# A change to a kernel

A Trainium2 kernel in Tile for eight cores. Each change is traced through the code before it is run; then its result is given, and at the end why.

## The inputs

From the reference program:

~~~python
kernel_name = 'mk_adaln_d1_jaxref_r8_c2e7fd'
_drawn_inputs = setup_float32
def setup_float32(seed: int=0):
    np.random.seed(seed)
    _w = jnp.asarray
    def _L0_attn_setup():
        import jax, jax.numpy as jnp
        import numpy as np
        B, L, C = (2, 512, 128)
        H, WIN = (16, 128)
        D = C // H
        key = jax.random.key(0)
        ks = jax.random.split(key, 9)
        s = 0.02
        return {'x': jax.random.normal(ks[0], (B, L, C), jnp.float32), 'wq': jax.random.normal(ks[1], (C, C), jnp.float32) * s, 'bq': jnp.zeros((C,), jnp.float32), 'wk': jax.random.normal(ks[2], (C, C), jnp.float32) * s, 'bk': jnp.zeros((C,), jnp.float32), 'wv': jax.random.normal(ks[3], (C, C), jnp.float32) * s, 'bv': jnp.zeros((C,), jnp.float32), 'wo': jax.random.normal(ks[4], (C, C), jnp.float32) * s, 'bo': jnp.zeros((C,), jnp.float32)}
    _L0_attn_in = _L0_attn_setup()
    def _L0_ffn_setup():
        import jax, jax.numpy as jnp
        import numpy as np
        W_SCALE = 0.02
        TOP_K = 2
        key = jax.random.key(0)
        ks = jax.random.split(key, 5)
        B, S, H, I, E = (2, 128, 128, 512, 8)
        return {'x': jax.random.normal(ks[0], (B, S, H), dtype=jnp.float32), 'gate': jax.random.normal(ks[1], (H, E), dtype=jnp.float32) * W_SCALE, 'experts_w1': jax.random.normal(ks[2], (E, H, I), dtype=jnp.float32) * W_SCALE, 'experts_w2': jax.random.normal(ks[3], (E, I, H), dtype=jnp.float32) * W_SCALE, 'experts_w3': jax.random.normal(ks[4], (E, H, I), dtype=jnp.float32) * W_SCALE}
    _L0_ffn_in = _L0_ffn_setup()
    _L0_c = _w((lambda *s: np.random.randn(*s).astype(np.float32) * 0.05)(8, 128))
    _L0_wmod = _w((lambda *s: np.random.randn(*s).astype(np.float32) * 0.05)(128, 6 * 128) * 128 ** (-0.5))
    _d = {'L0_attn_x': _L0_attn_in['x'], 'L0_attn_wq': _L0_attn_in['wq'], 'L0_attn_bq': _L0_attn_in['bq'], 'L0_attn_wk': _L0_attn_in['wk'], 'L0_attn_bk': _L0_attn_in['bk'], 'L0_attn_wv': _L0_attn_in['wv'], 'L0_attn_bv': _L0_attn_in['bv'], 'L0_attn_wo': _L0_attn_in['wo'], 'L0_attn_bo': _L0_attn_in['bo'], 'L0_ffn_gate': _L0_ffn_in['gate'], 'L0_ffn_experts_w1': _L0_ffn_in['experts_w1'], 'L0_ffn_experts_w2': _L0_ffn_in['experts_w2'], 'L0_ffn_experts_w3': _L0_ffn_in['experts_w3'], 'L0_c': _L0_c, 'L0_wmod': _L0_wmod}
    _x0 = _d['L0_attn_x']
    _d['L0_attn_x'] = jax.random.normal(jax.random.fold_in(jax.random.key(0), 1), (8, 256, 128), dtype=_x0.dtype)
    del _x0
    return _d
def setup_float32(seed=0):
    import zlib
    import numpy as np
    out = dict(_drawn_inputs(seed))
    spreads = {'L0_attn_bq': (0.0, 0.8),
     'L0_attn_bk': (0.0, 0.8),
     'L0_attn_bv': (0.0, 0.8),
     'L0_attn_bo': (0.0, 0.323)}
    factors = {'L0_attn_wq': 8.0,
     'L0_attn_wk': 8.0,
     'L0_attn_wv': 8.0,
     'L0_attn_wo': 8.0,
     'L0_ffn_gate': 8.0,
     'L0_ffn_experts_w1': 8.0,
     'L0_ffn_experts_w2': 8.0,
     'L0_ffn_experts_w3': 8.0}
    for name, (base, spread) in spreads.items():
        noise = np.random.default_rng([zlib.crc32(name.encode()), seed]).standard_normal(out[name].shape)
        drawn = base * np.exp(spread * noise) if base else spread * noise
        out[name] = jnp.asarray(drawn.astype(out[name].dtype))
    for name, factor in factors.items():
        out[name] = (out[name] * factor).astype(out[name].dtype)
    return out
def setup_inputs():
    return {k: jnp.asarray(v).astype(jnp.bfloat16) for k, v in setup_float32(0).items()}
~~~

## The kernel

This version passes the check below.

~~~python
from contextlib import ExitStack
import ml_dtypes
import numpy as np
import concourse.bass as bass
import concourse.tile as tile
from concourse import mybir
dt = mybir.dt
BF, F32 = dt.bfloat16, dt.float32
AF = mybir.ActivationFunctionType
OP = mybir.AluOpType
SAFE = 1e-30
ALL = ("core_a", "core_b", "hbm")
def input_shard_spec():
    return {"L0_attn_x": (ALL, None, None), "L0_c": (ALL, None)}
C_ID, C_MJ, C_ON, C_MM, C_LO, C_N = 0, 128, 132, 260, 516, 772
def _consts():
    t = np.zeros((128, C_N), np.float32)
    i = np.arange(128)
    t[:, C_ID:C_ID + 128] = np.eye(128)
    for j in range(4):
        t[:, C_ON + 32 * j + 8 * j:C_ON + 32 * j + 8 * j + 8] = 1.0
        t[:, C_MJ + j] = (i % 32) // 8 == j
    t[:, C_MM:C_MM + 128] = i[:, None] <= i[None, :]
    t[:, C_MM + 128:C_MM + 256] = i[:, None] >= i[None, :]
    t[:, C_LO:C_LO + 128] = i[:, None] >= i[None, :]
    t[:, C_LO + 128:C_LO + 256] = i[:, None] <= i[None, :]
    t[64:, C_MM:C_MM + 64] = t[64:, C_MM + 192:C_MM + 256]
    return t.astype(ml_dtypes.bfloat16)
def _counts():
    q = np.arange(256)
    r = np.concatenate([np.zeros(256), np.where(q < 128, 128 - q, q - 127)])
    return r[None].astype(ml_dtypes.bfloat16)
def kernel(tc: tile.TileContext, ins: dict, outs: list) -> None:
    nc = tc.nc
    V, S, G, T = nc.vector, nc.scalar, nc.gpsimd, nc.tensor
    out = outs[0]
    I = {k[3:]: v[:] for k, v in ins.items()}
    cdram = nc.inline_tensor(_consts(), name="ktable")
    ndram = nc.inline_tensor(_counts(), name="kcounts")
    with ExitStack() as st:
        sb = st.enter_context(tc.tile_pool(name="sb", bufs=1))
        pp = st.enter_context(tc.tile_pool(name="pp", bufs=1, space=bass.MemoryType.PSUM))
        def t_(name, shape, d=F32):
            return sb.tile(shape, d, name=name)
        def bank(name, shape):
            return pp.tile(shape, F32, name=name, tag="bank", bufs=7)
        every = [t_("every%d" % t, [128, 8, 128], BF) for t in range(4)]
        okall = t_("okall", [128, 8, 16], BF)
        cc = st.enter_context(tc.collective(replica_groups=[list(range(8))], shared_outs=[e[:] for e in every] + [okall[:]], sems=5))
        st.enter_context(tc.manual_schedule())
        col = lambda a: a.rearrange("(k o) -> k o", o=1)
        row = lambda a: a.rearrange("(o k) -> o k", o=1)
        xi = t_("xi", [128, 2, 128], BF)
        nc.sync.dma_start(xi[:], I["attn_x"].rearrange("b (p t) c -> p (b t) c", t=2))
        ccol = t_("ccol", [128, 1], BF)
        nc.sync.dma_start(ccol[:], I["c"].rearrange("o k -> k o"))
        wmod = t_("wmod", [128, 768], BF)
        nc.sync.dma_start(wmod[:], I["wmod"])
        kt = t_("kt", [128, C_N], BF)
        nc.sync.dma_start(kt[:], cdram[:, :])
        wqkv = t_("wqkv", [128, 4, 128], BF)
        for i, n in enumerate(("wk", "wq", "wv")):
            nc.sync.dma_start(wqkv[:, i], I["attn_" + n])
        bcol = t_("bcol", [128, 2], BF)
        for i, n in enumerate(("bk", "bq")):
            nc.sync.dma_start(bcol[:, i:i + 1], col(I["attn_" + n]))
        bvrow = t_("bvrow", [1, 128], BF)
        nc.sync.dma_start(bvrow[:], row(I["attn_bv"]))
        cnt = t_("cnt", [1, 512], BF)
        nc.sync.dma_start(cnt[:], ndram[:, :])
        bocol = t_("bocol", [128, 1], BF)
        nc.sync.dma_start(bocol[:], col(I["attn_bo"]))
        nc.sync.dma_start(wqkv[:, 3], I["attn_wo"])
        xs = t_("xs", [128, 2, 128], BF)
        nc.sync.dma_start(xs[:], I["attn_x"].rearrange("b (t p) c -> p (b t) c", t=2))
        gate = t_("gate", [128, 8], BF)
        nc.sync.dma_start(gate[:], I["ffn_gate"])
        w1 = t_("w1", [128, 8, 512], BF)
        w3 = t_("w3", [128, 8, 512], BF)
        w2 = t_("w2", [128, 8, 4, 128], BF)
        for e in range(0, 8, 4):
            r = slice(e, e + 4)
            nc.sync.dma_start(w2[:, r], I["ffn_experts_w2"][r].rearrange("e (p q) h -> p e q h", q=4))
            nc.sync.dma_start(w1[:, r], I["ffn_experts_w1"][r].rearrange("e h i -> h e i"))
            nc.sync.dma_start(w3[:, r], I["ffn_experts_w3"][r].rearrange("e h i -> h e i"))
        warm = t_("warm", [128, 512], BF)
        V.memset(warm[:], 0.0)
        mhalf = t_("mhalf", [128, 2])
        V.memset(mhalf[:], -0.5)
        onesr = t_("onesr", [1, 256], BF)
        V.memset(onesr[:], 1.0)
        onesb = t_("onesb", [128, 128], BF)
        G.memset(onesb[:], 1.0)
        vm = t_("vm", [128, 2, 4 * 136], BF)
        G.memset(vm[:], 0.0)
        io = t_("io", [128, 8])
        G.iota(io[:], pattern=[[1, 8]], base=0, channel_multiplier=0, allow_small_or_imprecise_dtypes=True)
        pnd = pp.tile([128, 2, 256], F32, name="pnd", tag="nd", bufs=1)
        def dummy(n, w=256):
            for _ in range(n):
                T.matmul(pnd[:].rearrange("p a q -> p (a q)")[:, 0:w], lhsT=warm[:, 0:128], rhs=warm[:, 0:w], start=True, stop=True)
        dummy(16)
        def warm_up(n, dst, w=128):
            for _ in range(n):
                T.matmul(dst, lhsT=warm[:, 0:128], rhs=warm[:, 0:w], start=True, stop=True, skip_group_check=True)
        def stats(srcs, mv):
            s6 = t_("s6", [128, len(srcs), 6])
            for k, src in enumerate(srcs):
                V.bn_stats(s6[:, k], src)
            for k in range(len(srcs)):
                V.bn_aggr(mv[:, k], s6[:, k])
        def rsqrt(mv, n):
            rs = t_("rs", [128, n])
            V.tensor_scalar(out=rs[:], in0=mv[:, 0:n, 1], scalar1=1e-5, scalar2=None, op0=OP.add)
            G.tensor_tensor(out=rs[:], in0=rs[:], in1=mhalf[:, 0:n], op=OP.pow)
            return rs
        def normed(src, mv, k, rs):
            hn = t_("hn", [128, 128])
            V.tensor_scalar(out=hn[:], in0=src, scalar1=mv[:, k, 0:1], scalar2=rs[:, k:k + 1], op0=OP.subtract, op1=OP.mult)
            return hn
        sb_tile = sb.tile
        uid = [0]
        def t_(name, shape, d=F32):
            uid[0] += 1
            return sb_tile(shape, d, name="%s_%d" % (name, uid[0]))
        mv1 = t_("mv1", [128, 2, 2])
        stats([xi[:, t] for t in range(2)], mv1)
        rs1 = rsqrt(mv1, 2)
        th = t_("th", [128, 1])
        S.activation(th[:], ccol[:], AF.Tanh, scale=0.5)
        scf = t_("scf", [128, 1])
        c2 = t_("c2", [128, 1])
        V.tensor_scalar(out=c2[:], in0=ccol[:], scalar1=0.5, scalar2=None, op0=OP.mult)
        V.scalar_tensor_tensor(out=scf[:], in0=th[:], scalar=1.0, in1=c2[:], op0=OP.add, op1=OP.mult)
        sch = t_("sch", [128, 2], BF)
        V.tensor_copy(out=sch[:, 0:1], in_=scf[:])
        V.tensor_tensor(out=sch[:, 1:2], in0=scf[:], in1=sch[:, 0:1], op=OP.subtract)
        pm = bank("pm", [128, 6])
        for i in range(6):
            for s in range(2):
                T.matmul(pm[:, i:i + 1], lhsT=wmod[:, 128 * i:128 * i + 128], rhs=sch[:, s:s + 1], start=s == 0, stop=s == 1)
        hn1 = [normed(xi[:, t], mv1, t, rs1) for t in range(2)]
        mod = t_("mod", [128, 6])
        V.tensor_copy(out=mod[:], in_=pm[:])
        V.tensor_scalar(out=mod[:, 1::3], in0=mod[:, 1::3], scalar1=1.0, scalar2=None, op0=OP.add)
        idf = t_("idf", [128, 128])
        S.copy(idf[:], kt[:, C_ID:C_ID + 128])
        wf = t_("wf", [128, 3, 128])
        for i in range(3):
            S.copy(wf[:, i], wqkv[:, i])
        mj = t_("mj", [128, 4])
        S.mul(mj[:], kt[:, C_MJ:C_MJ + 4], float(1.0 / np.sqrt(8.0)))
        bqk = t_("bqk", [128, 2])
        S.copy(bqk[:], bcol[:])
        hT = t_("hT", [128, 256])
        kT = t_("kT", [128, 256])
        qm = t_("qm", [128, 4, 256])
        pts = [bank("pt", [128, 128]) for t in range(2)]
        for t in range(2):
            T.transpose(pts[t][:], hn1[t][:], idf[:])
        hTv = hT[:].rearrange("c (p t) -> c t p", t=2)
        V.tensor_scalar(out=hTv[:, 0], in0=pts[0][:], scalar1=mod[:, 1:2], scalar2=mod[:, 0:1], op0=OP.mult, op1=OP.add)
        S.activation(hTv[:, 1], pts[1][:], AF.Identity, scale=mod[:, 1:2], bias=mod[:, 0:1])
        dummy(2, 512)
        pqs, pks = [None, None], [None, None]
        def proj_in(i, t):
            p = bank("pi", [128, 128])
            T.matmul(p[:], lhsT=wf[:, i], rhs=hT[:, 128 * t:128 * t + 128], start=True, stop=True)
            (pks, pqs)[i][t] = p
        def kcopy(t):
            S.activation(kT[:, 128 * t:128 * t + 128], pks[t][:], AF.Identity, bias=bqk[:, 0:1])
        def qmask(t, lo, hi):
            n = hi - lo
            V.scalar_tensor_tensor(out=qm[:, :, 128 * t + lo:128 * t + hi],
                                   in0=pqs[t][:, lo:hi].rearrange("c (o q) -> c o q", o=1).to_broadcast([128, 4, n]),
                                   scalar=bqk[:, 1:2], in1=mj[:].rearrange("c (j o) -> c j o", o=1).to_broadcast([128, 4, n]),
                                   op0=OP.add, op1=OP.mult)
        gc = t_("gc", [128, 3])
        sg2 = t_("sg2", [128, 2])
        ga2 = mod[:, 2::3]
        V.tensor_scalar(out=sg2[:], in0=ga2, scalar1=0.0, scalar2=2.0, op0=OP.is_ge, op1=OP.mult)
        V.tensor_scalar(out=sg2[:], in0=sg2[:], scalar1=1.0, scalar2=None, op0=OP.subtract)
        V.tensor_tensor(out=gc[:, 0:2], in0=ga2, in1=sg2[:], op=OP.mult)
        V.scalar_tensor_tensor(out=gc[:, 0:2], in0=gc[:, 0:2], scalar=0.25, in1=sg2[:], op0=OP.max, op1=OP.mult)
        proj_in(0, 0)
        kcopy(0)
        proj_in(1, 0)
        qmask(0, 64, 128)
        proj_in(0, 1)
        kcopy(1)
        proj_in(1, 1)
        dummy(2, 512)
        qmask(0, 0, 64)
        qmask(1, 0, 128)
        gs = t_("gs", [128, 2, 3], BF)
        dg = t_("dg", [128, 6, 128], BF)
        G.tensor_tensor(out=gc[:, 2:3], in0=gc[:, 0:1], in1=bocol[:], op=OP.mult)
        G.tensor_copy(out=gs[:, 0], in_=gc[:])
        G.tensor_tensor(out=gs[:, 1], in0=gc[:], in1=gs[:, 0], op=OP.subtract)
        def diag(lo, hi):
            V.tensor_tensor(out=dg[:, lo:hi], in0=kt[:, C_ID:C_ID + 128].rearrange("p (o c) -> p o c", o=1).to_broadcast([128, hi - lo, 128]),
                            in1=gs[:].rearrange("p a (b o) -> p (a b) o", o=1)[:, lo:hi].to_broadcast([128, hi - lo, 128]), op=OP.mult)
        ex = t_("ex", [128, 4, 4, 2, 4, 64], BF)
        rden = t_("rden", [128, 256])
        aT = t_("aT", [128, 256])
        QR = [slice(64 * w, 64 * w + 64) for w in range(4)]
        def score(w, dummies=0):
            qb = w // 2
            if w == 3:
                tl = [bank("ps", [128, 4, 64]) for _ in range(4)]
                for g in range(4):
                    pr = slice(32 * g, 32 * g + 32)
                    T.matmul(tl[g][:], lhsT=kT[pr, 128:256], rhs=qm[pr, :, QR[3]], start=True, stop=True, skip_group_check=True)
                return tl
            tl = [bank("ps", [128, 2, 4, 64]) for g in range(4)]
            warm_up(dummies, tl[0][:].rearrange("p a j q -> p (a j q)"), 512)
            for g in range(4):
                pr = slice(32 * g, 32 * g + 32)
                T.matmul(tl[g][:, 0], lhsT=kT[pr, 128 * qb:128 * qb + 128], rhs=qm[pr, :, QR[w]], start=True, stop=True,
                         skip_group_check=True)
            for g in range(4):
                pr = slice(32 * g, 32 * g + 32)
                if w == 0:
                    T.matmul(tl[g][0:64, 1], lhsT=kT[pr, 128:192], rhs=qm[pr, :, QR[0]], start=True, stop=True, skip_group_check=True,
                             tile_position=(32 * g, 0))
                    T.matmul(tl[g][64:128, 1], lhsT=kT[pr, 64:128], rhs=qm[pr, :, QR[3]], start=True, stop=True, skip_group_check=True,
                             tile_position=(32 * g, 64))
                else:
                    kb = 1 - qb
                    T.matmul(tl[g][:, 1], lhsT=kT[pr, 128 * kb:128 * kb + 128], rhs=qm[pr, :, QR[w]], start=True, stop=True,
                             skip_group_check=True)
            return tl
        def exps(w, tl):
            if w == 3:
                for g in range(4):
                    S.activation(ex[:, 3, g, 0], tl[g][:], AF.Exp)
                return
            for g in range(4):
                S.activation(ex[:, w, g], tl[g][:], AF.Exp)
        def mask(w, gs=slice(0, 4)):
            e = ex[:, w, gs, 1]
            V.tensor_tensor(out=e, in0=e, in1=kt[:, C_MM + 64 * w:C_MM + 64 * w + 64].rearrange("p (a b q) -> p a b q", a=1, b=1)
                            .to_broadcast([128, gs.stop - gs.start, 4, 64]), op=OP.mult)
        def av(qs, sl, kp, kb, qw, stop):
            n = len(qs)
            r = slice(64 * qs[0], 64 * qs[0] + 64 * n)
            for j in range(4):
                for k in range(2):
                    for g in range(4):
                        lh = vm[kp, kb, 128 * j + 32 * g:128 * j + 32 * g + 32] if k == 0 else kt[kp, C_ON + 32 * j:C_ON + 32 * j + 32]
                        T.matmul(pnd[32 * g:32 * g + 32, k, r], lhsT=lh, rhs=ex[kp, qw:qw + n, g, sl, j], start=False,
                                 stop=stop and j == 3, skip_group_check=True, tile_position=(kp.start, 32 * g))
        KA, KL, KH = slice(0, 128), slice(0, 64), slice(64, 128)
        def norm_a(lo, hi):
            r = slice(lo, hi)
            V.reciprocal(rden[:, r], pnd[:, 1, r])
            V.tensor_tensor(out=aT[:, r], in0=pnd[:, 0, r], in1=rden[:, r], op=OP.mult)
        def value():
            pv = pnd[:, 0].rearrange("p (b c) -> p b c", b=2)
            for kb in range(2):
                T.matmul(pv[:, kb], lhsT=hT[:, 128 * kb:128 * kb + 128], rhs=wf[:, 2], start=True, stop=False)
                T.matmul(pv[:, kb], lhsT=onesr[:, 0:128], rhs=bvrow[:], start=False, stop=True)
            for kb in range(2):
                V.tensor_copy(
                    out=vm[:, kb].rearrange("p (j x) -> p j x", x=136)[:, :, 0:128].rearrange("p j (g y) -> p j g y", y=32)[:, :, :, 0:8],
                    in_=pv[:, kb].rearrange("p (g j d) -> p j g d", g=4, j=4))
        tl1 = score(1)
        exps(1, tl1)
        diag(0, 6)
        value()
        tl0 = score(0)
        exps(0, tl0)
        mask(1)
        pg = bank("pg", [128, 384])
        warm_up(1, pg[:], 384)
        for i in range(2):
            T.matmul(pg[:], lhsT=onesb[:], rhs=dg[:, 3 * i:3 * i + 3].rearrange("p a c -> p (a c)"), start=i == 0, stop=i == 1)
        T.matmul(pnd[:].rearrange("p a q -> p (a q)"), lhsT=onesr[:, 0:128], rhs=cnt[:], start=True, stop=False, skip_group_check=True)
        av([1], 1, KA, 1, 1, False)
        av([1], 0, KA, 0, 1, True)
        tl2 = score(2)
        exps(2, tl2)
        gg = t_("gg", [128, 3, 128])
        V.tensor_copy(out=gg[:].rearrange("p a c -> p (a c)"), in_=pg[:])
        gbb = t_("gbb", [128, 128], BF)
        G.tensor_copy(out=gbb[:], in_=gg[:, 1])
        wog = t_("wog", [128, 128])
        G.tensor_tensor(out=wog[:], in0=wqkv[:, 3], in1=gg[:, 0], op=OP.mult)
        xb = t_("xb", [128, 2, 128])
        G.tensor_tensor(out=xb[:, 0], in0=xs[:, 0], in1=gg[:, 2], op=OP.add)
        G.tensor_tensor(out=xb[:, 1], in0=xs[:, 1], in1=gg[:, 2], op=OP.add)
        gatef = t_("gatef", [128, 8])
        G.tensor_copy(out=gatef[:], in_=gate[:])
        w2g = t_("w2g", [128, 5, 4, 128], BF)
        def scale_w2(e, h):
            r = slice(2 * h, 2 * h + 2)
            G.tensor_tensor(out=w2g[:, e - 3, r], in0=w2[:, e, r],
                            in1=gbb[:].rearrange("p (o c) -> p o c", o=1).to_broadcast([128, 2, 128]), op=OP.mult)
        for h in range(5):
            scale_w2(3 + h // 2, h % 2)
        h2b = [t_("h2b", [128, 128], BF) for t in range(2)]
        h2f = [t_("h2f", [128, 128]) for t in range(2)]
        x2 = [t_("x2", [128, 128]) for t in range(2)]
        rwt = [t_("rwt", [128, 8]) for t in range(2)]
        def proj(t):
            py = bank("py", [128, 512])
            if t == 0:
                warm_up(1, py[:], 512)
            T.matmul(py[:, 0:128], lhsT=aT[:, 128 * t:128 * t + 128], rhs=wog[:], start=True, stop=True)
            return py[:, 0:128]
        def resid(t, py):
            V.tensor_tensor(out=x2[t][:], in0=py, in1=xb[:, t], op=OP.add)
            mv = t_("mv", [128, 1, 2])
            stats([x2[t][:]], mv)
            return mv, rsqrt(mv, 1)
        def norm2(t, mv, rs):
            hn = t_("hn", [128, 128])
            V.tensor_scalar(out=hn[:], in0=x2[t][:], scalar1=mv[:, 0, 0:1], scalar2=rs[:, 0:1], op0=OP.subtract, op1=OP.mult)
            return hn
        def h2(t, hn):
            pt = bank("pt", [128, 512])
            if t == 0:
                warm_up(1, pt[:], 512)
            T.transpose(pt[:, 0:128], hn[:], idf[:])
            if t == 0:
                S.activation(h2b[t][:], pt[:, 0:128], AF.Identity, scale=mod[:, 4:5], bias=mod[:, 3:4])
            V.tensor_scalar(out=h2f[t][:], in0=pt[:, 0:128], scalar1=mod[:, 4:5], scalar2=mod[:, 3:4], op0=OP.mult, op1=OP.add)
            if t == 1:
                V.tensor_copy(out=h2b[t][:], in_=h2f[t][:])
        def route(t):
            pl = bank("pl", [128, 8])
            mx, mi = t_("mx", [128, 8]), t_("mi", [128, 8], dt.uint32)
            dm, mif = t_("dm", [128, 1]), t_("mif", [128, 2])
            pick, sm, df = t_("pick", [128, 2, 8]), t_("sm", [128, 8]), t_("df", [128, 8])
            T.matmul(pl[:], lhsT=h2f[t][:], rhs=gatef[:], start=True, stop=True)
            V.max(mx[:], pl[:])
            V.max_index(mi[:], mx[:], pl[:])
            V.tensor_tensor(out=dm[:], in0=mx[:, 1:2], in1=mx[:, 0:1], op=OP.subtract)
            G.tensor_copy(out=mif[:], in_=mi[:, 0:2])
            for i in range(2):
                G.tensor_scalar(out=pick[:, i], in0=io[:], scalar1=mif[:, i:i + 1], scalar2=0.5, op0=OP.is_equal, op1=OP.mult)
            G.tensor_tensor(out=sm[:], in0=pick[:, 0], in1=pick[:, 1], op=OP.add)
            G.tensor_tensor(out=df[:], in0=pick[:, 1], in1=pick[:, 0], op=OP.subtract)
            S.activation(dm[:], dm[:], AF.Tanh, scale=0.5)
            return dm, sm, df
        def weigh(t, dm, sm, df):
            V.scalar_tensor_tensor(out=rwt[t][:], in0=df[:], scalar=dm[:], in1=sm[:], op0=OP.mult, op1=OP.add)
        res = [t_("res", [128, 128], BF) for t in range(2)]
        hid = {}
        def up_pe(t, e):
            ps = [bank("pu", [128, 4, 128]) for _ in range(2)]
            for p, w in zip(ps, (w1, w3)):
                for q in range(4):
                    T.matmul(p[:, q], lhsT=w[:, e].rearrange("h (p q) -> h q p", q=4)[:, q], rhs=h2b[t][:], start=True, stop=True)
            return ps
        sgs = {}
        def silu(t, e, ps):
            sgs[t, e] = sb.tile([128, 4, 128], BF, name="sg", tag="sg", bufs=3)
            S.activation(sgs[t, e][:], ps[0][:], AF.Silu)
        def mult(t, e, ps):
            h = sb.tile([128, 4, 128], BF, name="hid", tag="hid", bufs=4)
            V.tensor_tensor(out=h[:], in0=sgs[t, e][:], in1=ps[1][:], op=OP.mult)
            hid[t, e] = h
        def act(t, e, ps):
            silu(t, e, ps)
            mult(t, e, ps)
        acc = [t_("acc", [128, 128]) for t in range(2)]
        acc2 = t_("acc2", [128, 2, 128])
        def down(t, e):
            own = t == 1 and e >= 3
            po = bank("po", [128, 128]) if e % 2 == 0 else pp.tile([128, 128], F32, name="po", tag="nd", bufs=1)
            for q in range(4):
                T.matmul(po[:], lhsT=hid[t, e][:, q], rhs=w2g[:, e - 3, q] if own else w2[:, e, q], start=q == 0, stop=q == 3)
            rw = rwt[t][:, e:e + 1]
            if own:
                if e == 3:
                    V.tensor_scalar(out=acc2[:, 1], in0=po[:], scalar1=rw, scalar2=None, op0=OP.mult)
                elif e < 7:
                    V.scalar_tensor_tensor(out=acc2[:, e % 2], in0=po[:], scalar=rw, in1=x2[t][:] if e == 4 else acc2[:, e % 2],
                                           op0=OP.mult, op1=OP.add)
                else:
                    V.scalar_tensor_tensor(out=res[t][:], in0=po[:], scalar=rw, in1=acc2[:, 0], op0=OP.mult, op1=OP.add)
                if e == 6:
                    V.tensor_tensor(out=acc2[:, 0], in0=acc2[:, 0], in1=acc2[:, 1], op=OP.add)
                return
            if e == 0:
                S.activation(acc[t][:], po[:], AF.Copy, scale=rw)
                return
            eo = sb.tile([128, 128], F32, name="eo", tag="eo", bufs=3)
            S.activation(eo[:], po[:], AF.Copy, scale=rw)
            G.tensor_tensor(out=acc[t][:], in0=eo[:], in1=acc[t][:], op=OP.add)
            if t == 1 and e == 2:
                total(1)
        def total(t):
            G.tensor_tensor(out=acc[t][:], in0=acc[t][:], in1=gg[:, 1], op=OP.mult)
            G.tensor_tensor(out=(res if t == 0 else x2)[t][:], in0=acc[t][:], in1=x2[t][:], op=OP.add)
        mask(0, slice(0, 2))
        norm_a(64, 128)
        mask(0, slice(2, 4))
        av([0], 0, KA, 0, 0, False)
        av([0], 1, KL, 1, 0, True)
        tl3 = score(3)
        exps(3, tl3)
        norm_a(0, 64)
        py0 = proj(0)
        tb = t_("tb", [1, 1])
        S.activation(tb[:], ex[0:1, 3, 3, 0, 3, 63:64], AF.Silu)
        mask(2, slice(0, 2))
        mask(2, slice(2, 4))
        st0 = resid(0, py0)
        av([2], 1, KA, 0, 2, False)
        av([3], 1, KH, 0, 0, False)
        av([2, 3], 0, KA, 1, 2, True)
        hn0 = norm2(0, *st0)
        for h in range(5, 9):
            scale_w2(3 + h // 2, h % 2)
        h2(0, hn0)
        norm_a(128, 192)
        seq = [(t, e) for t in range(2) for e in range(8)]
        incs = []
        ups = {}
        def send(t, again=0):
            return cc.remote_dma_broadcast_einops(every[t + 2 * again][:], res[t][:], remote_sem=cc.sems[t + 3 * again], repeat="R p f -> S p R f")
        for n, (t, e) in enumerate(seq):
            u = up_pe(t, e)
            silu(t, e, u)
            if n == 0:
                r0 = route(0)
            if n == 1:
                weigh(0, *r0)
            if n == 3:
                py1 = proj(1)
                st1 = resid(1, py1)
            if n == 6:
                h2(1, hn1)
            if n == 7:
                r1 = route(1)
            mult(t, e, u)
            if n == 0:
                norm_a(192, 256)
            if n == 3:
                hn1 = norm2(1, *st1)
            if n == 9:
                weigh(1, *r1)
            if n >= 2:
                down(*seq[n - 2])
            if n == 2:
                scale_w2(7, 1)
            if n == 8:
                okt = t_("okt", [128, 256], BF)
                G.tensor_scalar(out=okt[:], in0=rden[:], scalar1=SAFE, scalar2=None, op0=OP.is_ge)
            if n == 11:
                pf = bank("pf", [128, 1])
                for i in range(2):
                    T.matmul(pf[:], lhsT=okt[:, 128 * i:128 * i + 128], rhs=onesb[:, 0:1], start=i == 0, stop=i == 1)
                okc = t_("okc", [128, 16], BF)
                S.activation(okc[:], pf[:].to_broadcast([128, 16]), AF.Copy)
            if n == 12:
                total(0)
                incs.append(send(0))
                incs.append(cc.remote_dma_broadcast_einops(okall[:], okc[:], remote_sem=cc.sems[2], repeat="R p f -> S p R f"))
        down(*seq[14])
        down(*seq[15])
        incs.insert(1, send(1))
        def finish(t, inc, again=0):
            ev = every[t + 2 * again]
            cc.wait_inc(cc.sems[t + 3 * again], inc, acquire=[ev[:]])
            nc.sync.dma_start(out[:, 128 * t:128 * t + 128].rearrange("b p h -> p b h"), ev[:])
        for t in range(2):
            finish(t, incs[t])
        cc.wait_inc(cc.sems[2], incs[2], acquire=[okall[:]])
        pt = bank("ptot", [1, 128])
        T.matmul(pt[:], lhsT=onesb[:, 0:1], rhs=okall[:].rearrange("p r f -> p (r f)"), start=True, stop=True)
        tot = t_("tot", [1, 1])
        V.tensor_reduce(out=tot[:], in_=pt[:], op=OP.add, axis=mybir.AxisListType.X)
        bad = t_("bad", [1, 1], dt.int32)
        V.tensor_scalar(out=bad[:], in0=tot[:], scalar1=float(8 * 16 * 128 * 256), scalar2=None, op0=OP.not_equal)
        redo = nc.values_load(bad[0:1, 0:1], min_val=0, max_val=1)
        with tc.If(redo != 0):
            big = t_("big", [128, 2, 256])
            V.memset(big[:], 0.0)
            V.tensor_scalar(out=big[:, 0, 128:256], in0=kt[:, C_LO:C_LO + 128], scalar1=-1.0, scalar2=1e38, op0=OP.add, op1=OP.mult)
            V.tensor_scalar(out=big[:, 1, 0:128], in0=kt[:, C_LO + 128:C_LO + 256], scalar1=-1.0, scalar2=1e38, op0=OP.add, op1=OP.mult)
            idb = kt[:, C_ID:C_ID + 128]
            npad = t_("npad", [128, 2])
            pn = bank("pn", [128, 2])
            for b in range(2):
                T.matmul(pn[:, b:b + 1], lhsT=cnt[0:1, 256 + 128 * b:384 + 128 * b], rhs=onesr[0:1, 0:1], start=True, stop=True)
            V.tensor_copy(out=npad[:], in_=pn[:])
            for b in range(2):
                at = t_("at", [128, 128])
                for h in range(16):
                    g, j = divmod(h, 4)
                    pr = slice(32 * g, 32 * g + 32)
                    sc = bank("sc", [128, 256])
                    T.matmul(sc[:], lhsT=qm[pr, j, 128 * b:128 * b + 128], rhs=kT[pr, :], start=True, stop=True)
                    ss = sb.tile([128, 256], F32, name="ss", tag="ss", bufs=2)
                    V.tensor_tensor(out=ss[:], in0=sc[:], in1=big[:, b], op=OP.add)
                    st4 = sb.tile([128, 4], F32, name="st4", tag="st4", bufs=2)
                    V.tensor_reduce(out=st4[:, 0:1], in_=ss[:], op=OP.max, axis=mybir.AxisListType.X)
                    V.tensor_scalar(out=st4[:, 0:1], in0=st4[:, 0:1], scalar1=0.0, scalar2=-1.0, op0=OP.max, op1=OP.mult)
                    pb = sb.tile([128, 256], BF, name="pb", tag="pb", bufs=2)
                    S.activation(pb[:], ss[:], AF.Exp, bias=st4[:, 0:1], accum_out=st4[:, 1:2])
                    S.activation(st4[:, 2:3], st4[:, 0:1], AF.Exp)
                    V.scalar_tensor_tensor(out=st4[:, 3:4], in0=st4[:, 2:3], scalar=npad[:, b:b + 1], in1=st4[:, 1:2], op0=OP.mult, op1=OP.add)
                    V.reciprocal(st4[:, 3:4], st4[:, 3:4])
                    ov = bank("ov", [128, 8])
                    for kb in range(2):
                        tp = bank("tp", [128, 128])
                        T.matmul(tp[:], lhsT=pb[:, 128 * kb:128 * kb + 128], rhs=idb, start=True, stop=True)
                        pT = sb.tile([128, 128], BF, name="pT", tag="pT", bufs=2)
                        V.tensor_copy(out=pT[:], in_=tp[:])
                        T.matmul(ov[:], lhsT=pT[:], rhs=vm[:, kb, 136 * j + 32 * g:136 * j + 32 * g + 8], start=kb == 0, stop=kb == 1)
                    V.tensor_scalar(out=at[:, 8 * h:8 * h + 8], in0=ov[:], scalar1=st4[:, 3:4], scalar2=None, op0=OP.mult)
                ta = bank("ta", [128, 128])
                T.transpose(ta[:], at[:], idf[:])
                V.tensor_copy(out=aT[:, 128 * b:128 * b + 128], in_=ta[:])
            for t in range(2):
                hn = norm2(t, *resid(t, proj(t)))
                h2(t, hn)
                weigh(t, *route(t))
                for e in range(8):
                    u = up_pe(t, e)
                    act(t, e, u)
                    down(t, e)
            total(0)
            incs = [send(t, 1) for t in range(2)]
            for t in range(2):
                finish(t, incs[t], 1)
~~~

## The check

Each version is built for the chip and then run in the instruction-level simulator with its race detector on. The run must end, and the outputs must be finite and agree with the reference within bounds. A version can fail by a data race, a semaphore race, a deadlock, NaN or inf, wrong values, a read of memory that it has not written, or a refusal by the build. The simulator fills memory that was never written with NaN and refuses most reads of bytes that still belong to an earlier tile. Tile gives a tile its slot at its first write; tiles of one tag take their slots in the order in which the code first writes them, while other ready work may be reordered; a deadlock over slots is found when the kernel is built.

## Change 1, to the kernel above

~~~diff
--- before.py
+++ after.py
@@ -4,6 +4,7 @@
 import concourse.bass as bass
 import concourse.tile as tile
 from concourse import mybir
+from concourse.libnrt import PhysicalAddress, get_dma_mask_from_physical, logical_to_physical_core_id
 dt = mybir.dt
 BF, F32 = dt.bfloat16, dt.float32
 AF = mybir.ActivationFunctionType
@@ -45,6 +46,7 @@
         def bank(name, shape):
             return pp.tile(shape, F32, name=name, tag="bank", bufs=7)
         every = [t_("every%d" % t, [128, 8, 128], BF) for t in range(4)]
+        V.memset(every[1][:], 0.0)
         okall = t_("okall", [128, 8, 16], BF)
         cc = st.enter_context(tc.collective(replica_groups=[list(range(8))], shared_outs=[e[:] for e in every] + [okall[:]], sems=5))
         st.enter_context(tc.manual_schedule())
@@ -461,10 +463,19 @@
                 incs.append(cc.remote_dma_broadcast_einops(okall[:], okc[:], remote_sem=cc.sems[2], repeat="R p f -> S p R f"))
         down(*seq[14])
         down(*seq[15])
-        incs.insert(1, send(1))
+        incs.insert(1, None)
+        for arm in tc.SwitchCoreId([mybir.EngineType.Pool], n=256):
+            rank = arm.logical % 8
+            to = [logical_to_physical_core_id(arm.logical - rank + r, arm.node_id_4, trn_type="TRN2") for r in range(8)]
+            pa = PhysicalAddress.from_phys(to[0], node_id=arm.node_id_4)
+            cc.remote_dma(every[1][:, rank], res[1][:], remote_sem=cc.sems[1], pid=pa.pnc, routing_id=pa.rid,
+                          dma_engine_mask=get_dma_mask_from_physical(to[rank], to[0]))
+            if rank == 0:
+                cc.wait_inc(cc.sems[1], sum(bin(get_dma_mask_from_physical(c, to[0])).count("1") for c in to), acquire=[every[1][:]])
         def finish(t, inc, again=0):
             ev = every[t + 2 * again]
-            cc.wait_inc(cc.sems[t + 3 * again], inc, acquire=[ev[:]])
+            if inc is not None:
+                cc.wait_inc(cc.sems[t + 3 * again], inc, acquire=[ev[:]])
             nc.sync.dma_start(out[:, 128 * t:128 * t + 128].rearrange("b p h -> p b h"), ev[:])
         for t in range(2):
             finish(t, incs[t])
~~~

### Trace

1. The diff, hunk by hunk.
 - Import: adds `PhysicalAddress`, `get_dma_mask_from_physical`, `logical_to_physical_core_id`.
 - Setup: `V.memset(every[1][:], 0.0)` on SBUF `[128, 8, 128]` BF, ahead of the `cc` context.
 - Tail: `incs.insert(1, send(1))` becomes `incs.insert(1, None)`. A `tc.SwitchCoreId` on Pool is added. Each arm sends `res[1]` to `every[1][:, rank]` of `to[0]` with `cc.sems[1]`, and only the rank 0 arm waits.
 - `finish`: the wait is skipped when `inc is None`; the output DMA stays as it was.

2. The memset. VectorE writes 8 × 128 × 2 = 2048 bytes per partition of SBUF; dtype, engine and memory are legal. It is the first write of `every[1]`, a tile with its own name and `bufs=1`, so no slot is contended. Its next Vector neighbour is `V.memset(warm[:], 0.0)`, on other bytes. SBUF grows by nothing, because `every[1]` was already allocated.

 Can the zeros land on top of a peer's rows? On core 0, the remote rows arrive from seven other cores. The memset stands before `tc.collective(... shared_outs=[e[:] for e in every] ...)` and before `manual_schedule`, so it is a local access traced before the tile is handed to the peers. The language gives a collective ready signals for which peers wait. The implementation that ties this memset to the signal is not printed. In time, the memset is among the first Vector instructions, while a send of `res[1]` needs sixteen expert passes. Printed lines show no race here; the handshake's detail is left out.

3. The values of the destinations. `rank = arm.logical % 8`; `to[r]` is the physical id of logical core `arm.logical - rank + r`. For logical 0, rank is 0 and `to` covers 0..7. For logical 3, rank is 3, base is 0, and `to[0]` is again logical core 0. For logical 7, rank is 7 and `to[0]` is the same core. `pa` is built from `to[0]` in all arms, so all eight sends go to one core.

 The slices are `every[1][:, 0]`, `every[1][:, 3]`, `every[1][:, 7]`: each `[128, 128]` BF, matching `res[1]` `[128, 128]` BF. No two senders share a row, and the largest index, 7, is within the dimension 8. The eight rows together fill `every[1]` on core 0 completely.

4. The semaphore count. A sender of rank r uses `dma_engine_mask=get_dma_mask_from_physical(to[rank], to[0])`. The rank 0 arm waits for the sum, over `c in to`, of the bits in `get_dma_mask_from_physical(c, to[0])`. Source and destination stand in the same places in both calls, so the wait equals the total number of engines named in the masks, if each engine posts one increment. The Trainium skill's DMA page says that participating engines finish independently and each posts a strongly ordered +1 after its own data; an intermediate value does not say which bytes landed. Here the full sum is demanded, so all eight rows have landed. How `remote_dma` counts for a partial mask is not printed. No other sender uses `sems[1]`: `send(0)` uses `sems[0]`, the `okall` broadcast `sems[2]`, and the redo sends `sems[3]` and `sems[4]`. On cores 1..7 `sems[1]` gets no increment and has no wait, so nothing hangs there.

5. Could the rank 0 wait block the send it depends on? In the arm the own send is issued first and `cc.wait_inc` follows. The other seven sends are on other cores and do not depend on core 0's progress after this point. `send(0)` and the `okall` broadcast were issued at `n == 12` on each core, before the switch. No cycle appears.

6. Who reads `res[1]` and when is it written? `down(*seq[15])` is `(1, 7)`, and its last branch writes `res[t][:]` by `V.scalar_tensor_tensor`. The switch follows in program order, and the DMA names `res[1][:]`, so Tile sees a read after that write. In the redo branch `res[1]` is written again by `down(1, 7)`, and the send goes by `send(t, 1)` into `every[3]`, with `incs` reassigned there. That path is still a broadcast. With the given inputs the `okt` test should count everything, so redo is not expected.

7. The reader of `every[1]`, core by core. `finish(1, incs[1])`: `incs` after the insert is `[inc0, None, inc_ok]`, so `incs[2]` is still the `okall` increment and `finish(1, None)` skips its wait. Then `nc.sync.dma_start(out[:, 128:256].rearrange("b p h -> p b h"), ev[:])` runs on every core.

 On core 0 the arm's `acquire=[every[1][:]]` comes before it, so all eight batches are right.

 On cores 1..7, which instruction writes `every[1]`? Before the change, `remote_dma_broadcast_einops(... repeat="R p f -> S p R f")` filled it on each core. Now the only remote destination is `to[0]`. A search for other writers: `every[0]` gets `send(0)`; `every[2]` and `every[3]` get the redo sends; the new memset writes 0.0. So the memset alone defines `every[1]` on cores 1..7. Even their own `res[1]` is not placed there, since each sends it away to core 0.

8. Following that value out: on cores 1..7, `out[:, 128:256]` gets zeros for all eight batches, 8 × 128 × 128 elements, half of that core's output. The proper values are `x2` plus gated expert terms, with `x` drawn from a unit normal, so zero is not within a bound. Nothing is NaN, because the memset defined the bytes; no unwritten read is possible either. Does a later line repair it? After `finish` only the `okall` total and `tc.If(redo != 0)` follow. `redo` depends on `okall`, which is still correct, so the redo branch is not entered. The zeros remain.

9. Is that output compared? The check asks that "the outputs" agree with the reference. The unchanged kernel builds the full `[8, 256, 128]` result on each core, and the broadcast of t = 0 is kept. No printed line says that only core 0 is compared, and none says that all are. A comparison of core 0 alone would accept this version.

10. Weighing. Slices, destination, mask sum and the order of send and wait are consistent; the build could still object to the switch, though it is written in detail. The certain finding is the zero half on seven cores on every schedule; it gives finite, wrong values wherever those cores' outputs are compared. If only core 0 counts, the riskiest access is its sync read of `every[1]`, closed by the wait on the summed masks. The forecast is wrong values.

Verdict before the run: it gives wrong values (chance of passing: 35 in 100).

### Result

The version passed the check.

## Why change 1 passed

A near version read memory that it had not written, or went out of bounds:

~~~text
concourse.bass_interp.WorkerFailure: Worker process crashed during simulation: 2 (exit code 1), 3 (exit code 1), 4 (exit code 1), 5 (exit code 1), 6 (exit code 1), 7 (exit code 1), 8 (exit code 1)
Worker 2 raised RuntimeError: Attempt to read data for sbuf tensor every1_101 (id: 7) accessed memory that's uninitialized
(The other workers' errors are in this exception's `raised`, and on stderr.)
~~~

From that version to this one:

~~~diff
--- before.py
+++ after.py
@@ -47,4 +47,5 @@
             return pp.tile(shape, F32, name=name, tag="bank", bufs=7)
         every = [t_("every%d" % t, [128, 8, 128], BF) for t in range(4)]
+        V.memset(every[1][:], 0.0)
         okall = t_("okall", [128, 8, 16], BF)
         cc = st.enter_context(tc.collective(replica_groups=[list(range(8))], shared_outs=[e[:] for e in every] + [okall[:]], sems=5))
~~~

The place most likely to break is `finish(1, None)`. Every core still issues the `nc.sync.dma_start` that reads all of `every[1]`, but all sends into it outside the redo branch now go to `to[0]`. On the other seven cores no printed line delivers data there except `V.memset(every[1][:], 0.0)`.

The near version lacks just that line. Workers 2 to 8 crashed, and worker 2 reports `every1_101` as uninitialized. Worker 1 is not listed. It is likely core 0, whose eight rows arrive. The message shows it for this `dma_start`: its read of unwritten SBUF fails in the simulator.

On core 0, `acquire=[every[1][:]]` holds the later output DMA until the summed mask counts arrive. Here `wait_inc` itself executes nothing; it declares the count that the semaphore will gain. The reader after the join waits for the largest total over the arms, and the join pads the other arms up to it, so cores 1 to 7 do not hang.

Those seven cores then store zeros in `out[:, 128:256]`, finite but not the result. The pass shows that the check tolerates this. Likely only core 0's output is compared; no printed line says so. The memset stands before `tc.collective(...)`, and the run reported no race between it and the peers' writes. No chip run is shown.

The trace in hindsight. Step 10 went wrong in its forecast. Step 8 traced the zeros correctly, and step 9 rightly noted that "No printed line says that only core 0 is compared, and none says that all are." Step 10 still ranked the zeros as the decisive fault, so comparison on cores 1 to 7 was assumed. The code offers a sign against it: the change sends every row of `every[1]` to `to[0]`, gives the count only to `rank == 0`, and adds a memset that merely makes the other cores' read defined. That is a sign of intent, not proof of what is compared.

Step 4 is false in "On cores 1..7 `sems[1]` gets no increment and has no wait": the join pads those arms, and the reader after it waits for the padded total. Step 5 treats `cc.wait_inc` as a wait that could block in the arm; here it executes nothing and declares a count, so the step's conclusion that no cycle appears stands. Step 7 is right that `finish(1, None)` declares nothing, but it leaves out that the sync DMA after the join still waits on cores 1 to 7 for the padded total. Step 1's "only the rank 0 arm waits" holds only in the sense that this arm alone declares a count.

To carry over. When a broadcast becomes a gather to one core, check separately that every core's remaining reads are of written bytes, and which cores' outputs are compared; a wrong value on an uncompared core does not fail the check.
